# A change to a kernel

A Trainium2 kernel in raw Bass. Each change is traced through the code before it is run; then its result is given, and at the end why.

## The kernel

This version passes the check below. Parts that the changes do not touch are left out, as marked.

~~~python
from contextlib import ExitStack
import itertools
import numpy as np
import concourse.bass as bass
from concourse import mybir
F32 = mybir.dt.float32
BF16 = mybir.dt.bfloat16
I16 = mybir.dt.int16
I32 = mybir.dt.int32
ALU = mybir.AluOpType
ACT = mybir.ActivationFunctionType
AX = mybir.AxisListType
P = 128
BANK = 512
B = 8
S = 100
T = B * S
NT = -(-T // P)
TR = T - (NT - 1) * P
SE = 1444
D = 256
DC = D // P
# ... lines 23 to 26 left out
class Space:
# ... lines 28 to 34 left out
    def sb(self, name, shape, dt=F32):
        return self.ctx.enter_context(self.nc.sbuf_tensor(f"{self.stage}_{name}", shape, dt))
    def ps(self, name, shape, dt=F32):
        return self.ctx.enter_context(self.nc.psum_tensor(f"{self.stage}_{name}", shape, dt))
    def sem(self, name):
        self.sems.append(self.nc.alloc_semaphore(f"{self.stage}_{name}"))
        return self.sems[-1]
class Chain:
    def __init__(self, eng, sem, base=0):
        self.eng, self.sem, self.base, self.n = eng, sem, base, 0
# ... lines 45 to 51 left out
def token_tiles(ap):
    full = ap[0:(NT - 1) * P, :].rearrange("(n p) d -> p n d", p=P)
    return full, ap[(NT - 1) * P:T, :]
def constants(nc, ident, ones):
    with ExitStack() as ctx:
        sp = Space(nc, ctx, "const")
# ... lines 58 to 60 left out
        def _(pool):
            pool.memset(ident[:, :], 0.0).then_inc(zeroed, 1)
            pool.wait_ge(zeroed, 1)
            pool.affine_select(out=ident[:, :], in_=ident[:, :], compare_op=ALU.not_equal, fill=1.0, base=0,
                               pattern=[[-1, P]], channel_multiplier=1).then_inc(made, 1)
            pool.memset(ones[:, :], 1.0).then_inc(made, 1)
def layer_norm(nc, stage, ident, x_src, add_src, gate, x_dst, xnT, xrow=None):
    with ExitStack() as ctx:
        sp = Space(nc, ctx, stage)
# ... lines 70 to 72 left out
        add = sp.sb("add", [P, NT, D]) if add_src is not None else None
# ... lines 74 to 76 left out
        loaded, cleared, tanhed, summed = (sp.sem(n) for n in ("loaded", "cleared", "tanhed", "summed"))
        dve_own, sqrted, normed, turned, evac, stored, var_ready = (
# ... lines 79 to 139 left out
        def _(pe):
# ... lines 141 to 143 left out
            for j in range(4):
                c, n0 = j // 2, 4 * (j % 2)
                tiles = range(n0, min(n0 + 4, NT))
                for n in tiles:
                    rows = P if n < NT - 1 else TR
                    at = (n - n0) * P
# ... lines 150 to 153 left out
KC = -(-SE // P)
KR = SE - (KC - 1) * P
SOFT = float(HD) ** -0.5
def attention0(nc, ident, ones, xnT, ctxT, maskT, Wq, bq, Wk, bkT, Wv, bvT, Wo, qn_w, kn_w, out):
    G = NH // NKV
    W = G * S
    NSLOT = B * NKV
    THIRD = KC // 3
# ... lines 162 to 165 left out
    ORDER = (1, 2, 0)
    rows_of = lambda c: P if c < KC - 1 else KR
    rows_in = lambda n: P if n < NT - 1 else TR
    with ExitStack() as ctx:
        sp = Space(nc, ctx, "a0")
# ... lines 171 to 195 left out
        acc = sp.sb("acc", [P, W])
# ... lines 197 to 206 left out
        bank = [psum[:, i, :] for i in range(8)]
        OB, MB = bank[6], bank[7]
# ... lines 209 to 261 left out
        def _(pe):
# ... lines 263 to 282 left out
            def project_keys(s, turns):
                b, g = divmod(s, NKV)
                for m in turns:
                    i = ORDER[m]
                    at, w = parts[i]
# ... lines 288 to 406 left out
        def _(dve):
# ... lines 408 to 411 left out
            def shift_queries(n):
                r = rows_in(n)
                for j in range(4):
# ... lines 415 to 417 left out
                    at = slice(j * BANK, (j + 1) * BANK)
# ... lines 419 to 480 left out
            def subtract(s):
# ... lines 482 to 485 left out
                for i in range(3):
                    at = slice(THIRD * i, THIRD * (i + 1))
# ... lines 488 to 526 left out
        def _(act):
            act.wait_ge(set_up, 2)
            def square_queries(n):
                r = rows_in(n)
                for j in range(4):
                    at = slice(j * BANK, (j + 1) * BANK)
# ... lines 533 to 550 left out
            def keys(s, m):
                g = s % NKV
                i = ORDER[m]
                at, w = parts[i]
# ... lines 555 to 560 left out
            def values(s, j):
# ... lines 562 to 564 left out
                if j < 2:
                    act.copy(V[:, s % 2, 4 * j:4 * j + 4, :].rearrange("p c d -> p (c d)"), bank[j][:, :]).then_inc(v_done, 1)
                else:
                    act.copy(V[:, s % 2, 8:11, :].rearrange("p c d -> p (c d)"), bank[2][:, 0:3 * HD])
                    act.copy(V[0:KR, s % 2, 11, :], bank[2][0:KR, 3 * HD:4 * HD]).then_inc(v_done, 1)
# ... lines 570 to 576 left out
            def exponential(s, i):
                at = slice(THIRD * i, THIRD * (i + 1))
                act.wait_ge(sub_done, 3 * s + i + 1)
                act.activation(pT[:, at, :], pT[:, at, :], ACT.Exp).then_inc(exp_done, 1)
            def copy_sum(s):
# ... lines 582 to 584 left out
                act.copy(total[:, :], bank[5][:, 0:W]).then_inc(sum_copied, 1)
# ... lines 586 to 607 left out
def route(own, pe_logits, exped, logits, gate, small, top, E, index_weight):
    dve = own.eng
    G, work, prob_ = gate[:, 0], gate[:, 1], gate[:, 2]
    masks = [gate[:, 3 + i] for i in range(top)]
# ... lines 612 to 617 left out
    dve.nop().then_inc(exped[0], 1)
# ... lines 619 to 631 left out
def moe0(nc, ident, ones, xnT, xrow, gateT, wi, wo, out):
    HC = I0 // P
    W4 = 4 * CAP
    NS = 4
    with ExitStack() as ctx:
        sp = Space(nc, ctx, "m0")
        gw = sp.sb("gw", [P, DC, E0])
        before = sp.sb("before", [P, P])
        slot_no = sp.sb("slot_no", [P, CAP])
        index_weight = sp.sb("index_weight", [P, NT, E0])
        gate = sp.sb("gate", [P, 4, NT, E0])
# ... lines 643 to 653 left out
        bank = [psum[:, i, :] for i in range(8)]
# ... lines 655 to 657 left out
        (set_up, loaded, logits_ready, to_exp, exp_done, own_, masked, ranked, spread, xd_ready, xd_evac,
         dt_ready, dt_evac, h_ready, gelu_done, e_ready, e_evac, ans_ready, ans_evac, stored,
         pool_own) = (sp.sem(n) for n in names)
        w_in = [sp.sem(f"w_in{j}") for j in range(NS)]
        block = ctx.enter_context(nc.Block())
        logits = bank[0][:, 0:NT * E0].rearrange("p (n e) -> p n e", n=NT)
        ranks = bank[1][:, 0:NT * E0].rearrange("p (n e) -> p n e", n=NT)
        @block.gpsimd
        def _(pool):
            pool.memset(before[:, :], 1.0).then_inc(pool_own, 1)
            pool.iota(slot_no[:, :], [[1, CAP]], 0, 0, allow_small_or_imprecise_dtypes=True).then_inc(set_up, 1)
            pool.iota(index_weight[:, :, :], [[0, NT], [-1, E0]], E0, 0,
                      allow_small_or_imprecise_dtypes=True).then_inc(set_up, 1)
            pool.memset(gate[:, 0], 0.0).then_inc(set_up, 1)
            pool.wait_ge(pool_own, 1)
            pool.affine_select(out=before[:, :], in_=before[:, :], compare_op=ALU.is_gt, fill=0.0, base=0,
                               pattern=[[1, P]], channel_multiplier=-1).then_inc(set_up, 1)
        @block.sync
        def _(sync):
            sync.dma_start(gw[:, :, :], gateT.rearrange("(c p) e -> p c e", p=P)).then_inc(loaded, 16)
            for i in range(0, E0 // NS):
                for j in range(NS):
                    sync.wait_ge(e_ready, NS * i + j + 1)
                    sync.dma_start(wi_t[:, j, :, :],
                                   wi[NS * i + j].rearrange("(c p) n -> p c n", p=P)).then_inc(w_in[j], 16)
                    sync.dma_start(wo_t[:, j, :, :],
                                   wo[NS * i + j].rearrange("(c p) n -> p c n", p=P)).then_inc(w_in[j], 16)
            full, rest = token_tiles(out)
            sync.wait_ge(ans_evac, NT)
            sync.dma_start(full, ans[:, 0:NT - 1, :]).then_inc(stored, 16)
            sync.dma_start(rest, ans[0:TR, NT - 1, :]).then_inc(stored, 16)
            sync.wait_ge(stored, 32)
        @block.vector
        def _(dve):
            own = Chain(dve, own_)
            dve.wait_ge(set_up, 4)
            prob_, masks = route(own, logits_ready, (to_exp, exp_done), logits, gate, small, 1, E0,
                                 index_weight[:, :, :])
            mask = masks[0]
            dve.nop().then_inc(masked, 1)
# ... lines 698 to 709 left out
            for n in range(NT):
                dve.tensor_tensor(disp[:, n, :, :], slot_is[:, n, :].unsqueeze(1).to_broadcast([P, E0, CAP]),
                                  kept[:, n, :].unsqueeze(2).to_broadcast([P, E0, CAP]),
                                  ALU.mult).then_inc(spread, 1)
            for j in range(4):
                k, half = j // 2, j % 2
# ... lines 716 to 718 left out
            for e in range(E0):
                for half in range(2):
                    w = min(4, NT - 4 * half)
                    cols = min(w * P, T - 4 * P * half)
                    dve.wait_ge(dt_ready, 2 * e + half + 1)
                    dve.tensor_copy(dispT[:, e, 4 * P * half:4 * P * half + cols],
                                    bank[6 + half][0:CAP, 0:cols]).then_inc(dt_evac, 1)
# ... lines 726 to 730 left out
            for n in range(NT):
                dve.wait_ge(ans_ready, n + 1)
                dve.tensor_scalar(ans[:, n, :], bank[n % 2][:, 0:D], small[:, 4, n:n + 1], None,
                                  ALU.mult).then_inc(ans_evac, 1)
        @block.scalar
        def _(act):
            act.wait_ge(to_exp, 1)
            act.activation(gate[:, 2], gate[:, 2], ACT.Exp).then_inc(exp_done, 1)
            for i in range(0, E0 // 2):
                for j in range(2):
                    if j == 0:
                        act.wait_ge(e_ready, NS + 2 * i)
                    for half in range(2):
                        act.wait_ge(h_ready, 4 * i + 2 * j + half + 1)
                        act.activation(hid[:, j, 4 * half:4 * half + 4, :].rearrange("p c s -> p (c s)"),
                                       bank[half + 2 * j][:, 0:W4], ACT.Gelu).then_inc(gelu_done, 1)
        @block.tensor
        def _(pe):
            pe.nop().then_inc(e_ready, NS)
            pe.wait_ge(loaded, 16)
            for n in range(NT):
                rows = P if n < NT - 1 else TR
                for k in range(DC):
                    mm = pe.matmul(logits[0:rows, n, :], xnT[:, k, n * P:n * P + rows], gw[:, k, :],
                                   start=(k == 0), stop=(k == DC - 1))
            mm.then_inc(logits_ready, 1)
            pe.wait_ge(masked, 1)
            pe.wait_ge(set_up, 4)
            for n in range(NT):
                for m in range(n + 1):
                    mm = pe.matmul(ranks[:, n, :], before[:, :] if m == n else ones[:, :], gate[:, 3, m, :],
# ... lines 762 to 764 left out
            for j in range(4):
                k, half = j // 2, j % 2
                for n in range(NT):
                    rows = P if n < NT - 1 else TR
                    mm = pe.matmul(bank[2 + j][:, 0:W4], xrow[0:rows, n, k * P:(k + 1) * P],
                                   disp[0:rows, n, 4 * half:4 * half + 4, :].rearrange("p e c -> p (e c)"),
                                   start=(n == 0), stop=(n == NT - 1))
                mm.then_inc(xd_ready, 1)
            for e in range(E0):
                for half in range(2):
                    if e:
                        pe.wait_ge(dt_evac, 2 * (e - 1) + half + 1)
                    for m in range(min(4, NT - 4 * half)):
                        n = 4 * half + m
                        rows = P if n < NT - 1 else TR
                        mm = pe.transpose(bank[6 + half][0:CAP, m * P:m * P + rows], disp[0:rows, n, e, :],
                                          ident[0:rows, 0:rows])
                    mm.then_inc(dt_ready, 1)
            pe.wait_ge(xd_evac, 4)
            def pair(ii, i, p):
                for j in range(2):
                    pe.wait_ge(w_in[2 * p + j], 32 * (ii + 1))
                    for half in range(2):
                        pe.wait_ge(gelu_done, 4 * i)
                        for c in range(4):
                            for k in range(DC):
                                mm = pe.matmul(bank[half + 2 * j][:, c * CAP:(c + 1) * CAP],
                                               wi_t[:, 2 * p + j, k, (4 * half + c) * P:(4 * half + c + 1) * P],
                                               xd[:, k, bass.ds(2 * i + j, 1), :].rearrange("p a c -> p (a c)"),
                                               start=(k == 0), stop=(k == DC - 1))
                        mm.then_inc(h_ready, 1)
                for j in range(2):
                    pe.wait_ge(gelu_done, 4 * i + 2 * j + 2)
                    pe.wait_ge(e_evac, 2 * i)
                    for c in range(HC):
                        mm = pe.matmul(bank[4 + j][0:CAP, 0:D], hid[:, j, c, :], wo_t[:, 2 * p + j, c, :],
                                       start=(c == 0), stop=(c == HC - 1))
                    mm.then_inc(e_ready, 1)
            for ii in range(0, E0 // NS):
                for p in range(NS // 2):
                    pair(ii, NS // 2 * ii + p, p)
            pe.wait_ge(e_evac, E0)
            for n in range(NT):
                rows = P if n < NT - 1 else TR
                if n >= 2:
                    pe.wait_ge(ans_evac, n - 1)
                for e in range(E0):
# ... lines 812 to 945 stand in the diff
NR = 4
RK = B * SE // NR
CH = 2 * -(-RK // (2 * P))
CR = (RK - (CH - 2) * P) // 2
NM = -(-RK // BANK)
LW = RK - (NM - 1) * BANK
LN255 = float(np.log(255.0))
QT1 = T // P
NMAIN = H1 * QT1
NLEFT = H1 // 4
NTILE = NMAIN + NLEFT
def kv1(nc, ident, ones, ctxT, Wkv, bkv, k_dram, v_dram, sv_dram):
    NPAIR = CH // 2
    assert NPAIR == 2 * NM
    rows_in = lambda u: P if u < NPAIR - 1 else CR
    def keys_of(u, c):
        at = 2 * u * P
        return slice(at + c * P, at + (c + 1) * P) if u < NPAIR - 1 else slice(at + c, RK, 2)
    C = H1 * HD1
    with ExitStack() as ctx:
        sp = Space(nc, ctx, "kv")
        w = sp.sb("w", [P, DC, 2 * C])
        bias = sp.sb("bias", [P, 2 * C])
        cx = sp.sb("ctx", [P, DC, RK])
        vrow = sp.sb("vrow", [P, NR * CH, C])
        vraw = sp.sb("vraw", [P, 2, 2, C])
# ... lines 972 to 987 left out
        names = ("w_in", "cx_used", "kv_ready", "k_evac", "v_evac", "v_added", "own", "khat_done", "hi_done", "split",
                 "turned", "t_evac", "vm_ready", "vt_ready", "vd_done", "vs_ready", "stored", "id_done", "v_done", "sv_done")
        (w_in, cx_used, kv_ready, k_evac, v_evac, v_added, own_, khat_done, hi_done, split, turned, t_evac, vm_ready, vt_ready,
         vd_done, vs_ready, stored, id_done, v_done, sv_done) = (sp.sem(n) for n in names)
        passed = sp.sem("passed")
        abs_done = sp.sem("abs_done")
        cx_in = [sp.sem(f"cx_in{m}") for m in range(NM)]
        stored_k = [sp.sem(f"stored_k{i}") for i in range(2)]
        stored_v = [sp.sem(f"stored_v{i}") for i in range(2)]
        block = ctx.enter_context(nc.Block())
        width = [BANK] * (NM - 1) + [LW]
        def values_of(j):
            at = slice(j * CH, (j + 1) * CH)
            return vrow[:, at, :], vint[:, j % 2].rearrange("p h c d -> p c h d")
        @block.sync
        def _(sync):
            sync.dma_start(w[:, :, :], Wkv.rearrange("(c p) n -> p c n", p=P)).then_inc(w_in, 16)
            sync.dma_start(bias[:, :], bkv.to_broadcast([P, 2 * C])).then_inc(w_in, 16)
            def load(r, m):
                sync.wait_ge(cx_used, NM * r + m + 1)
                at = m * BANK
                sync.dma_start(cx[:, :, at:at + width[m]],
                               ctxT[:, :, bass.ds(r * RK + at, width[m])].rearrange("c p n -> p c n")
# ... lines 1011 to 1026 left out
            sync.dma_start(sv_dram.rearrange("(c p) a -> p c a", p=P), vcol[:, :, 1:2],
                           allow_slow_non_contiguous=True).then_inc(stored, 16)
            for j in range(NR):
                sync.wait_ge(v_done, j + 1)
                at = slice(j * CH, (j + 1) * CH)
                sync.dma_start(v_dram[:, :, at, :].rearrange("h p c d -> p h (c d)"),
                               vint[:, j % 2].rearrange("p h c d -> p h (c d)")).then_inc(stored_v[j % 2], 16)
            sync.wait_ge(stored, 16)
# ... lines 1035 to 1039 left out
        def _(pool):
            pool.tensor_copy(id16[:, :], ident[:, :]).then_inc(id_done, 1)
# ... lines 1042 to 1044 left out
            pool.wait_ge(w_in, 32)
# ... lines 1046 to 1054 left out
            for r in range(0, NR):
                for u in range(NPAIR):
# ... lines 1057 to 1059 left out
                    pool.tensor_tensor(v, vraw[0:n, u % 2, 0:count, :],
                                       bias[0:n, C:2 * C].unsqueeze(1).to_broadcast([n, count, C]),
                                       ALU.add).then_inc(v_added, 1)
# ... lines 1063 to 1066 left out
        def _(pe):
            pe.nop().then_inc(cx_used, NM)
            pe.wait_ge(w_in, 32)
            pe.wait_ge(id_done, 2)
            for r in range(0, NR):
# ... lines 1072 to 1081 left out
                for u in range(NPAIR):
# ... lines 1083 to 1093 left out
                    if u % 2 == 1:
                        pe.nop().then_inc(cx_used, 1)
# ... lines 1096 to 1108 left out
        def _(act):
            def out_of_psum(r, u):
# ... lines 1111 to 1115 left out
                at = (u % 2) * 2 * P
                act.copy(kT[:, m % 2, :, at:at + count * n].rearrange("p q (n c) -> p c q n", c=count),
                         tps[:, u % 2, 0:count, :, 0:n]).then_inc(t_evac, 1)
            for r in range(0, NR):
                for u in range(NPAIR):
# ... lines 1121 to 1123 left out
                    act.copy(vraw[0:n, u % 2, 0:count, :], vps[0:n, u % 2, 0:count, :]).then_inc(v_evac, 1)
# ... lines 1125 to 1133 left out
        def _(dve):
            dve.wait_ge(w_in, 32)
# ... lines 1136 to 1140 left out
            def key_range(r, last=False):
                own = Chain(dve, own_, (OWN * NPAIR) * r)
                for u in range(NPAIR):
# ... lines 1144 to 1159 left out
                    dve.tensor_tensor(by_head(kh), by_head(k_),
                                      st[:, 1, 0:H].unsqueeze(2).to_broadcast([n, H, HD1]),
                                      ALU.mult).then_inc(khat_done, 1)
# ... lines 1163 to 1176 left out
            dve.nop().then_inc(sv_done, 1)
# ... lines 1178 to 1181 left out
            dve.nop().then_inc(vd_done, 1)
            dve.wait_ge(vs_ready, 1)
            own(dve.tensor_copy(vsc[:, :], xps[:, 1, 0:C]))
            for j in range(NR):
                v, to = values_of(j)
# ... lines 1187 to 1189 left out
                dve.tensor_scalar(to, v.rearrange("p c (h d) -> p c h d", h=H1), ROUND, ROUND, ALU.add,
                                  ALU.subtract).then_inc(v_done, 1)
def q1(nc, ident, xnT, Wq, bq, q_dram, nsq_dram, nsql_dram):
    C = H1 * HD1
    scale = float(HD1) ** -0.5
    with ExitStack() as ctx:
        sp = Space(nc, ctx, "q1")
# ... lines 1197 to 1207 left out
        (w_in, q_ready, own_, rep, turned, t_evac, stored, id_done, nsq) = (
            sp.sem(n) for n in names)
        stored_q = [sp.sem(f"stored_q{i}") for i in range(2)]
        block = ctx.enter_context(nc.Block())
        rows_of = lambda n: P if n < NT - 1 else TR
# ... lines 1213 to 1231 left out
        def _(pe):
            pe.wait_ge(w_in, 32)
            for n in range(NT):
                rows = rows_of(n)
# ... lines 1236 to 1241 left out
            for q4 in range(H1 // 4):
                if q4 >= 2:
                    pe.wait_ge(t_evac, q4 - 1)
                for n in range(NT):
                    rows = rows_of(n)
# ... lines 1247 to 1258 left out
        def _(dve):
# ... lines 1260 to 1262 left out
            for n in range(NT):
                rows = rows_of(n)
# ... lines 1265 to 1282 left out
def attention1(nc, ident, q_dram, nsq_dram, nsql_dram, k_dram, v_dram, sv_dram, Wp, bp, out):
    C = H1 * HD1
    NPAIR = 6
    NB = CH // 2
    UW = (3 * BANK, RK - 3 * BANK)
    UAT = (0, 3 * BANK)
# ... lines 1289 to 1305 left out
    with ExitStack() as ctx:
        sp = Space(nc, ctx, "a1")
# ... lines 1308 to 1329 left out
        res = sc[:, 1, 0:NT * D].rearrange("p (n d) -> p n d", n=NT)
        psum = sp.ps("banks", [P, 8, BANK])
        flat = psum[:, :, :].rearrange("p b n -> p (b n)")
        OB = (6, 7)
# ... lines 1334 to 1349 left out
        def _(sync):
# ... lines 1351 to 1386 left out
            sync.dma_start(svc[:, :], sv_dram.rearrange("(c p) a -> p (c a)", p=P),
                           allow_slow_non_contiguous=True).then_inc(w_in, 16)
            for g in range(NR):
                sync.dma_start(ql[rng(g)], q_dram[:, :, QT1 * P:T].rearrange("h p t -> p h t")).then_inc(w_in, 16)
            sync.dma_start(wp[:, :, :], Wp.rearrange("(c p) n -> p c n", p=P)).then_inc(w_in, 16)
            sync.dma_start(bpb[:, :], bp.to_broadcast([P, D])).then_inc(w_in, 16)
            sync.wait_ge(set_up, 1)
# ... lines 1394 to 1404 left out
            full, rest = token_tiles(out)
            sync.wait_ge(res_done, NT)
            sync.dma_start(full, res[:, 0:NT - 1, :]).then_inc(stored, 16)
            sync.dma_start(rest, res[0:TR, NT - 1, :]).then_inc(stored, 16)
            sync.wait_ge(stored, 32)
        @block.gpsimd
        def _(pool):
            pool.memset(qb[:, 1], 0.0).then_inc(q_cleared[1], 1)
            pool.memset(pi[:, :, RK:], 0).then_inc(set_up, 1)
            for t in range(NTILE):
                for g in range(NR):
# ... lines 1416 to 1418 left out
                    pool.tensor_scalar(pt[:, g], pp[:, g].bitcast(U8).rearrange("p b (q s) -> p b s q", s=2),
                                       1.0, 0.0, ALU.mult, ALU.add).then_inc(conv_done, 1)
        @block.scalar
        def _(act):
            for t in range(NTILE):
# ... lines 1424 to 1427 left out
                for g in range(NR):
                    if t:
                        wait_apart(act, pt_in[g], 16 * t, passed)
                    act.activation(pi[:, g, 0:RK], sc[:, (NR * t + g) % NPAIR, :], ACT.Exp,
                                   bias=nb[:, t % 2:t % 2 + 1], scale=1.0,
                                   accum_out=sums[:, j % 3, order[t][2], g:g + 1]).then_inc(exp_done, 1)
        @block.vector
        def _(dve):
            dve.memset(qb[:, 0], 0.0).then_inc(q_cleared[0], 1)
            dve.wait_ge(nsq_in, 16 * 5)
            dve.tensor_scalar(sq[:, :], nsq[:, :], -1.0, None, ALU.mult).then_inc(dve_ready, 1)
# ... lines 1439 to 1442 left out
            def bias(t):
                dve.wait_ge(max_found, t + 1)
                if t >= 2:
                    dve.wait_ge(exp_done, NR * (t - 1))
                dve.tensor_scalar(nb[:, t % 2:t % 2 + 1], top[:, t % 2:t % 2 + 1], -1.0, LN255,
                                  ALU.mult, ALU.add).then_inc(bias_done, 1)
            def sum_up(j):
                dve.tensor_reduce(osc[:, 0, 0:groups[j][3]], sums[:, j % 3, 0:groups[j][3], :], AX.X, ALU.add).then_inc(o_own, 1)
# ... lines 1451 to 1453 left out
            def outputs(j):
# ... lines 1455 to 1457 left out
                if kind == "main":
                    got = psum[:, OB[j % 2], 0:QT1 * HD1].rearrange("p (t d) -> p t d", t=QT1)
                    dve.tensor_tensor(ao[:, 0:QT1, h * HD1:(h + 1) * HD1], got,
                                      osc[:, 1, :].unsqueeze(2).to_broadcast([P, QT1, HD1]), ALU.mult).then_inc(o_evac, 1)
                else:
                    for i in range(4):
                        rows, at = slice(32 * i, 32 * i + 32), (4 * h + i) * HD1
                        dve.tensor_tensor(ao[0:TR, NT - 1, at:at + HD1], psum[rows, OB[j % 2], i * HD1:(i + 1) * HD1],
                                          osc[rows, 1, 0:1].to_broadcast([TR, HD1]), ALU.mult).then_inc(o_evac, 1)
            def evacuate(t):
                j = leaves.get(t)
                for u in range(NU):
# ... lines 1470 to 1474 left out
                    dve.tensor_tensor_reduce(sc[:, (NR * t + g) % NPAIR, UAT[s]:UAT[s] + w],
                                             flat[:, s * 3 * BANK:s * 3 * BANK + w],
                                             sq[:, column[t]:column[t] + 1].to_broadcast([P, w]), 1.0, -HUGE,
                                             ALU.mult, ALU.max, mx[:, t % 2, u:u + 1]).then_inc(a_done, 1)
# ... lines 1479 to 1492 left out
            dve.wait_ge(exp_done, NR * NTILE)
# ... lines 1494 to 1496 left out
            dve.wait_ge(w_in, 16 * N_WEIGHTS)
            for j in range(4):
# ... lines 1499 to 1501 left out
                dve.tensor_scalar(aoT[:, c, n0 * P:n0 * P + w], psum[:, j, 0:w], svc[:, c:c + 1], None,
                                  ALU.mult).then_inc(aot_evac, 1)
            for n in range(NT):
                rows = P if n < NT - 1 else TR
                dve.wait_ge(res_ready, n + 1)
                dve.tensor_tensor(res[0:rows, n, :], psum[0:rows, 4 + n % 3, 0:D], bpb[0:rows, :],
                                  ALU.add).then_inc(res_done, 1)
        @block.tensor
        def _(pe):
            def keys(u):
                g, s = u // 2, u % 2
                for n in range(3):
                    at = UAT[s] + n * BANK
# ... lines 1515 to 1535 left out
            def main_values(par, qt, bank):
                at = qt * HD1
# ... lines 1538 to 1540 left out
            def weigh(what, tile, u):
                values, to = what
# ... lines 1543 to 1545 left out
                for k in range(NB):
                    blk, c = NB // 2 * s + k // 2, k % 2
                    rows = P if blk < NB - 1 else CR
# ... lines 1549 to 1552 left out
            def value_piece(k):
# ... lines 1554 to 1558 left out
                if kind == "main":
                    weigh(main_values(h % 2, qt, OB[j % 2]), t, u)
                else:
                    if u == 0:
                        pe.wait_ge(vl_in, 16 * NR * (h + 1))
                    weigh(left_values(OB[j % 2]), t, u)
            for t in range(NTILE):
# ... lines 1566 to 1570 left out
                else:
                    pe.wait_ge(w_in, 16 * N_WEIGHTS)
# ... lines 1573 to 1580 left out
            for j in range(4):
                c, n0 = j // 2, 4 * (j % 2)
                for n in range(n0, min(n0 + 4, NT)):
                    rows = P if n < NT - 1 else TR
                    at = (n - n0) * P
                    mm = pe.transpose(psum[:, j, at:at + rows], ao[0:rows, n, c * P:(c + 1) * P], ident[0:rows, 0:rows])
                mm.then_inc(aot_ready, 1)
            pe.wait_ge(aot_evac, 4)
            for n in range(NT):
                rows = P if n < NT - 1 else TR
                if n >= 3:
                    pe.wait_ge(res_done, n - 2)
                for c in range(DC):
                    mm = pe.matmul(psum[0:rows, 4 + n % 3, 0:D], aoT[:, c, n * P:n * P + rows], wp[:, c, :],
                                   start=(c == 0), stop=(c == DC - 1))
                mm.then_inc(res_ready, 1)
def build_program(nc, a, out):
    def dram(name, shape, dt=F32):
        return nc.dram_tensor(name, shape, dt, kind="Internal").ap()
    xa, xb, xc = (dram(f"x_{n}", (T, D)) for n in "abc")
    add0, add1, add2, add3 = (dram(f"add_{n}", (T, D)) for n in range(4))
    q_dram = dram("q_int", (H1, 2 * HD1, T), F16)
    nsq_dram, nsql_dram = dram("q_scale", (P, NMAIN)), dram("q_scale_last", (TR, H1))
    k_dram = dram("k_split", (H1, P, RK), F16)
    v_dram = dram("v_int", (H1, P, NR * CH, HD1), BF16)
    sv_dram = dram("v_scale", (H1 * HD1, 1))
    with ExitStack() as ctx:
        sp = Space(nc, ctx, "all")
        ident, ones, xnT = sp.sb("ident", [P, P]), sp.sb("ones", [P, P]), sp.sb("xnT", [P, DC, T])
        constants(nc, ident, ones)
        layer_norm(nc, "ln0", ident, a["x"], None, None, None, xnT)
        attention0(nc, ident, ones, xnT, a["ctxT"], a["maskT"], a["Wq0"], a["bq0"], a["Wk0"], a["bk0T"], a["Wv0"],
                   a["bv0T"], a["Wo0"], a["qn_w"], a["kn_w"], add0.rearrange("(b s) d -> b s d", b=B))
        with nc.sbuf_tensor("all_xrow", [P, NT, D], F32) as xrow:
            layer_norm(nc, "ln1", ident, a["x"], add0, a["g_xattn"][0:1, 0:1], xa, xnT, xrow)
            moe0(nc, ident, ones, xnT, xrow, a["gateT0"], a["wi0"], a["wo0"], add1)
        layer_norm(nc, "ln2", ident, xa, add1, a["g_ffn"][0:1, 0:1], xb, xnT)
        kv1(nc, ident, ones, a["ctxT"], a["Wkv1"], a["bkv1"], k_dram, v_dram, sv_dram)
# ... lines 1619 to 1634 stand in the diff
        "maskT": i["mask_1xSxS2_ff0"].reshape(S, SE).T,
        "g_xattn": row(i["g_xattn"]), "g_ffn": row(i["g_ffn"]),
        "Wq0": i["L0_xattn_Wq"], "bq0": row(i["L0_xattn_bq"]), "Wk0": i["L0_xattn_Wk"], "bk0T": i["L0_xattn_bk"].reshape(NKV, HD).T,
        "Wv0": i["L0_xattn_Wv"], "bv0T": i["L0_xattn_bv"].reshape(NKV, HD).T, "Wo0": i["L0_xattn_Wo"],
        "qn_w": col(i["L0_xattn_qn_w"]), "kn_w": col(i["L0_xattn_kn_w"]),
        "gateT0": i["L0_ffn_gate_weight"].T, "wi0": i["L0_ffn_wi"], "wo0": i["L0_ffn_wo"],
        "Wq1": i["L1_xattn_Wq"], "bq1": row(i["L1_xattn_bq"]), "Wkv1": i["L1_xattn_Wkv"],
        "bkv1": row(i["L1_xattn_bkv"]), "Wp1": i["L1_xattn_Wp"], "bp1": row(i["L1_xattn_bp"]),
        "gateT1": i["L1_ffn_Wr"].T, "Wgu1": gate_up, "Wd1": down,
    }
def kernel(**inputs):
    import concourse.bacc as bacc
    from concourse.bass_utils import run_bass_kernel_spmd
    arrays = {n: np.ascontiguousarray(v) for n, v in lay_out({k: np.asarray(v) for k, v in inputs.items()}).items()}
    nc = bacc.Bacc("TRN2", target_bir_lowering=False, num_devices=1)
    args = {n: nc.dram_tensor(f"in_{n}", v.shape, mybir.dt.from_np(v.dtype), kind="ExternalInput").ap()
            for n, v in arrays.items()}
    out = nc.dram_tensor("out", (T, D), F32, kind="ExternalOutput").ap()
    build_program(nc, args, out)
    r = run_bass_kernel_spmd(nc, [{f"in_{n}": v for n, v in arrays.items()}], core_ids=[0])
    return r.results[0]["out"].reshape(B, S, D)
~~~

## The check

Each version is built for the chip and then run in the instruction-level simulator with its race detector on. The run must end, and the outputs must be finite and agree with the reference within bounds. A version can fail by a data race, a semaphore race, a deadlock, NaN or inf, wrong values, a read of memory that it has not written, or a refusal by the build. The simulator fills memory that was never written with NaN and refuses most reads of bytes that still belong to an earlier tile.

## Change 1, to the kernel above

~~~diff
--- before.py
+++ after.py
@@ -812,134 +812,159 @@
                     mm = pe.matmul(bank[n % 2][0:rows, 0:D], dispT[:, e, n * P:n * P + rows], eo[:, e, :],
                                    start=(e == 0), stop=(e == E0 - 1))
                 mm.then_inc(ans_ready, 1)
-E1, F1, FC1 = 8, 176, 88
-NX1 = E1 + 2
+E1, F1, FS1 = 8, 176, 352
+NROUT = E1 * F1 // P
+NCH1 = -(-(E1 * F1 + FS1) // P)
 TH = T // 2
-def moe1(nc, xnT, WrT, Wgu, Wd, out):
-    FN = F1 // FC1
+def moe1(nc, ident, xnT, WrT, Wgu, Wd, out):
+    ORDER = list(range(NROUT, NCH1)) + list(range(NROUT))
+    STEPS = [(c, half) for c in ORDER for half in range(2)]
+    NSH = 2 * (NCH1 - NROUT)
+    TURN_AT = NSH - 2
+    GROUPS = (0, 32, 64)
+    assert NROUT * P == E1 * F1
+    rows_of = lambda n: P if n < NT - 1 else TR
     with ExitStack() as ctx:
         sp = Space(nc, ctx, "m1")
         gw = sp.sb("gw", [P, DC, E1])
         index_weight = sp.sb("index_weight", [P, NT, E1])
         gate = sp.sb("gate", [P, 5, NT, E1])
-        weight = sp.sb("weight", [P, NT, NX1])
-        wcol = sp.sb("wcol", [P, 2, NT])
         small = sp.sb("small", [P, 6, NT])
-        wgu = sp.sb("wgu", [P, 2, DC, 2, F1])
-        wd = sp.sb("wd", [FC1, 2, FN, D])
-        silu = sp.sb("silu", [FC1, 2, TH])
-        gu = sp.sb("gu", [FC1, FN, T])
-        acc = sp.sb("acc", [P, NT, D])
+        wtok = sp.sb("wtok", [P, NT, E1])
+        part = sp.sb("part", [P, 3, NT, E1], BF16)
+        wrow = sp.sb("wrow", [P, NT, 96])
+        owner32 = sp.sb("owner32", [E1, E1 * F1])
+        owner = sp.sb("owner", [96, E1 * F1], BF16)
+        wT = sp.sb("wT", [96, T], BF16)
+        wgu = sp.sb("wgu", [P, NCH1, DC, 2, P])
+        wd = sp.sb("wd", [P, NCH1, D])
+        silu = sp.sb("silu", [P, 2, TH])
+        gu = sp.sb("gu", [P, NCH1, T])
+        res = sp.sb("res", [P, NT, D])
         psum = sp.ps("banks", [P, 8, BANK])
         bank = [psum[:, i, :] for i in range(8)]
-        names = ("set_up", "loaded", "logits_ready", "to_exp", "exp_done", "own", "w_in0", "w_in1", "g_ready", "u_ready",
-                 "silu_done", "gu_done", "o_ready", "o_done", "wcol_in", "stored", "weighted")
-        (set_up, loaded, logits_ready, to_exp, exp_done, own_, w_in0, w_in1, g_ready, u_ready, silu_done, gu_done,
-         o_ready, o_done, wcol_in, stored, weighted) = (sp.sem(n) for n in names)
-        w_in = (w_in0, w_in1)
-        logits = bank[0][:, 0:NT * E1].rearrange("p (n e) -> p n e", n=NT)
-        NQ = FN * 2
+        GB, UB, WB, OB = bank[0:2], bank[2:4], bank[4:6], bank[6:8]
+        names = ("set_up", "pool_own", "loaded", "logits_ready", "to_exp", "exp_done", "own", "w_split", "w_turned", "wT_done",
+                 "wd_in", "g_ready", "u_ready", "w_ready", "silu_done", "gu_done", "gw_done", "o_ready", "o_done", "stored")
+        (set_up, pool_own, loaded, logits_ready, to_exp, exp_done, own_, w_split, w_turned, wT_done,
+         wd_in, g_ready, u_ready, w_ready, silu_done, gu_done, gw_done, o_ready, o_done, stored) = (sp.sem(n) for n in names)
+        wgu_in = [sp.sem(f"wgu_in{c}") for c in range(NCH1)]
+        logits = OB[0][:, 0:NT * E1].rearrange("p (n e) -> p n e", n=NT)
         block = ctx.enter_context(nc.Block())
         @block.gpsimd
         def _(pool):
             pool.iota(index_weight[:, :, :], [[0, NT], [-1, E1]], E1, 0,
                       allow_small_or_imprecise_dtypes=True).then_inc(set_up, 1)
             pool.memset(gate[:, 0], 0.0).then_inc(set_up, 1)
-            pool.memset(weight[:, :, E1:NX1], 1.0).then_inc(set_up, 1)
-            pool.memset(acc[:, :, :], 0.0).then_inc(set_up, 1)
+            pool.memset(wrow[:, :, :], 0.0).then_inc(set_up, 1)
+            pool.memset(owner32[:, :], 1.0).then_inc(pool_own, 1)
+            pool.memset(owner[:, :], 0.0).then_inc(pool_own, 1)
+            pool.wait_ge(pool_own, 2)
+            pool.affine_select(out=owner32[:, :], in_=owner32[:, :], compare_op=ALU.is_ge, fill=0.0, base=0,
+                               pattern=[[1, E1 * F1]], channel_multiplier=-F1).then_inc(pool_own, 1)
+            pool.wait_ge(pool_own, 3)
+            pool.affine_select(out=owner32[:, :], in_=owner32[:, :], compare_op=ALU.is_ge, fill=0.0, base=F1 - 1,
+                               pattern=[[-1, E1 * F1]], channel_multiplier=F1).then_inc(pool_own, 1)
+            pool.wait_ge(pool_own, 4)
+            for p in GROUPS:
+                pool.tensor_copy(owner[p:p + E1, :], owner32[:, :]).then_inc(set_up, 1)
         @block.sync
         def _(sync):
             sync.dma_start(gw[:, :, :], WrT.rearrange("(c p) e -> p c e", p=P)).then_inc(loaded, 16)
-            for i in range(0, NX1 // 2):
-                for j in range(2):
-                    sync.wait_ge(o_ready, 2 * NT * i + NT * j)
-                    sync.dma_start(wgu[:, j], Wgu[2 * i + j]).then_inc(w_in[j], 16)
-                    sync.dma_start(wd[:, j], Wd[2 * i + j]).then_inc(w_in[j], 16)
-            full, rest = token_tiles(out)
-            sync.wait_ge(o_done, NT * NX1)
-            sync.dma_start(full, acc[:, 0:NT - 1, :]).then_inc(stored, 16)
-            sync.dma_start(rest, acc[0:TR, NT - 1, :]).then_inc(stored, 16)
-            sync.wait_ge(stored, 32)
+            for c in ORDER:
+                sync.dma_start(wgu[:, c], Wgu[c]).then_inc(wgu_in[c], 16)
+            sync.dma_start(wd[:, :, :], Wd.rearrange("c p d -> p c d")).then_inc(wd_in, 16)
+            for n in range(NT):
+                sync.wait_ge(o_done, n + 1)
+                sync.dma_start(out[n * P:n * P + rows_of(n), :], res[0:rows_of(n), n, :]).then_inc(stored, 16)
+            sync.wait_ge(stored, 16 * NT)
         @block.scalar
         def _(act):
             act.wait_ge(to_exp, 1)
             act.activation(gate[:, 2], gate[:, 2], ACT.Exp).then_inc(exp_done, 1)
-            for i in range(0, NX1 // 2):
-                for j in range(2):
-                    for q in range(NQ):
-                        m = NQ * j + q
-                        act.wait_ge(g_ready, 2 * NQ * i + m + 1)
-                        if m >= 2:
-                            act.wait_ge(gu_done, 2 * NQ * i + m - 1)
-                        else:
-                            act.wait_ge(gu_done, 2 * NQ * i)
-                        act.activation(silu[:, q % 2, :], bank[q % 2][0:FC1, 0:TH], ACT.Silu).then_inc(silu_done, 1)
+            for i in range(len(STEPS)):
+                act.wait_ge(g_ready, i + 1)
+                if i >= 2:
+                    act.wait_ge(gu_done, i - 1)
+                act.activation(silu[:, i % 2, :], GB[i % 2][:, 0:TH], ACT.Silu).then_inc(silu_done, 1)
+                if i == TURN_AT:
+                    act.wait_ge(w_turned, 1)
+                    for half in range(2):
+                        at = half * 4 * P
+                        w = min(4 * P, T - at)
+                        act.copy(wT[:, at:at + w], OB[half][0:96, 0:w]).then_inc(wT_done, 1)
         @block.vector
         def _(dve):
             own = Chain(dve, own_)
-            dve.wait_ge(set_up, 4)
+            dve.wait_ge(set_up, 3)
             prob_, masks = route(own, logits_ready, (to_exp, exp_done), logits, gate, small, 2, E1,
                                  index_weight[:, :, :])
             own(dve.tensor_tensor(masks[0], masks[0], masks[1], ALU.add))
-            dve.tensor_tensor(weight[:, :, 0:E1], prob_, masks[0], ALU.mult).then_inc(weighted, 1)
-            dve.wait_ge(weighted, 1)
-            for i in range(0, NX1 // 2):
-                dve.wait_ge(o_done, 2 * NT * i)
-                dve.tensor_copy(wcol[:, :, :], weight[:, :, bass.ds(2 * i, 2)].rearrange("p n e -> p e n")
-                                ).then_inc(wcol_in, 1)
-                for j in range(2):
-                    for q in range(NQ):
-                        c, half = q // 2, q % 2
-                        m = NQ * j + q
-                        dve.wait_ge(silu_done, 2 * NQ * i + m + 1)
-                        dve.wait_ge(u_ready, 2 * NQ * i + m + 1)
-                        if q == 0:
-                            dve.wait_ge(o_ready, 2 * NT * i + NT * (j + 1))
-                        dve.tensor_tensor(gu[:, c, half * TH:(half + 1) * TH], silu[:, q % 2, :],
-                                          bank[2 + q % 2][0:FC1, 0:TH], ALU.mult).then_inc(gu_done, 1)
-                    if j == 0:
-                        dve.wait_ge(wcol_in, i + 1)
-                    for n in range(NT):
-                        rows = P if n < NT - 1 else TR
-                        dve.wait_ge(o_ready, 2 * NT * i + NT * (j + 1) + n + 1)
-                        if j:
-                            dve.wait_ge(o_done, 2 * NT * i + n + 1)
-                        dve.scalar_tensor_tensor(out=acc[0:rows, n, :], in0=bank[4 + n % 4][0:rows, 0:D],
-                                                 scalar=wcol[0:rows, j, n:n + 1], in1=acc[0:rows, n, :],
-                                                 op0=ALU.mult, op1=ALU.add).then_inc(o_done, 1)
+            own(dve.tensor_tensor(wtok[:, :, :], prob_, masks[0], ALU.mult))
+            for i, p in enumerate(GROUPS):
+                own(dve.tensor_copy(part[:, i], wtok[:, :, :]))
+                own(dve.tensor_copy(wrow[:, :, p:p + E1], part[:, i]))
+                if i < 2:
+                    own(dve.tensor_tensor(wtok[:, :, :], wtok[:, :, :], part[:, i], ALU.subtract))
+            dve.nop().then_inc(w_split, 1)
+            for i, (c, half) in enumerate(STEPS):
+                to = gu[:, c, half * TH:(half + 1) * TH]
+                dve.wait_ge(silu_done, i + 1)
+                dve.wait_ge(u_ready, i + 1)
+                dve.tensor_tensor(to, silu[:, i % 2, :], UB[i % 2][:, 0:TH], ALU.mult).then_inc(gu_done, 1)
+                if i >= NSH:
+                    dve.wait_ge(gu_done, i + 1)
+                    dve.wait_ge(w_ready, i - NSH + 1)
+                    dve.tensor_tensor(to, to, WB[i % 2][:, 0:TH], ALU.mult).then_inc(gw_done, 1)
+            for n in range(NT):
+                rows = rows_of(n)
+                dve.wait_ge(o_ready, n + 1)
+                dve.tensor_copy(res[0:rows, n, :], OB[n % 2][0:rows, 0:D]).then_inc(o_done, 1)
         @block.tensor
         def _(pe):
-            pe.nop().then_inc(o_ready, NT)
             pe.wait_ge(loaded, 16)
             for n in range(NT):
-                rows = P if n < NT - 1 else TR
+                rows = rows_of(n)
                 for k in range(DC):
                     mm = pe.matmul(logits[0:rows, n, :], xnT[:, k, n * P:n * P + rows], gw[:, k, :],
                                    start=(k == 0), stop=(k == DC - 1))
             mm.then_inc(logits_ready, 1)
-            pe.wait_ge(to_exp, 1)
-            for i in range(0, NX1 // 2):
-                for j in range(2):
-                    pe.wait_ge(w_in[j], 32 * (i + 1))
-                    for q in range(NQ):
-                        c, half = q // 2, q % 2
-                        m = NQ * j + q
-                        for which, ready in ((0, g_ready), (1, u_ready)):
-                            pe.wait_ge(gu_done, 2 * NQ * i + max(m - 1, 0))
-                            for k in range(DC):
-                                mm = pe.matmul(bank[2 * which + q % 2][0:FC1, 0:TH],
-                                               wgu[:, j, k, which, c * FC1:(c + 1) * FC1],
-                                               xnT[:, k, half * TH:(half + 1) * TH],
-                                               start=(k == 0), stop=(k == DC - 1))
-                            mm.then_inc(ready, 1)
-                    pe.wait_ge(gu_done, 2 * NQ * i + NQ * (j + 1))
+            for i, (c, half) in enumerate(STEPS):
+                if half == 0:
+                    pe.wait_ge(wgu_in[c], 16)
+                for which, to, ready, used in ((0, GB, g_ready, silu_done), (1, UB, u_ready, gu_done)):
+                    if i >= 2:
+                        pe.wait_ge(used, i - 1)
+                    for k in range(DC):
+                        mm = pe.matmul(to[i % 2][:, 0:TH], wgu[:, c, k, which, :], xnT[:, k, half * TH:(half + 1) * TH],
+                                       start=(k == 0), stop=(k == DC - 1))
+                    mm.then_inc(ready, 1)
+                if i == TURN_AT:
+                    pe.wait_ge(w_split, 1)
                     for n in range(NT):
-                        rows = P if n < NT - 1 else TR
-                        pe.wait_ge(o_done, 2 * NT * i + max(NT * j + n - 3, 0))
-                        for c in range(FN):
-                            mm = pe.matmul(bank[4 + n % 4][0:rows, 0:D], gu[:, c, n * P:n * P + rows],
-                                           wd[:, j, c, :], start=(c == 0), stop=(c == FN - 1))
-                        mm.then_inc(o_ready, 1)
+                        rows = rows_of(n)
+                        mm = pe.transpose(OB[n // 4][0:96, (n % 4) * P:(n % 4) * P + rows], wrow[0:rows, n, :],
+                                          ident[0:rows, 0:rows])
+                    mm.then_inc(w_turned, 1)
+                if i >= NSH:
+                    if i == NSH:
+                        pe.wait_ge(wT_done, 2)
+                        pe.wait_ge(set_up, 6)
+                    if i >= NSH + 2:
+                        pe.wait_ge(gw_done, i - NSH - 1)
+                    pe.matmul(WB[i % 2][:, 0:TH], owner[:, c * P:(c + 1) * P], wT[:, half * TH:(half + 1) * TH],
+                              start=True, stop=True).then_inc(w_ready, 1)
+            pe.wait_ge(wd_in, 16)
+            pe.wait_ge(gu_done, len(STEPS))
+            pe.wait_ge(gw_done, len(STEPS) - NSH)
+            for n in range(NT):
+                rows = rows_of(n)
+                if n >= 2:
+                    pe.wait_ge(o_done, n - 1)
+                for c in range(NCH1):
+                    mm = pe.matmul(OB[n % 2][0:rows, 0:D], gu[:, c, n * P:n * P + rows], wd[:, c, :],
+                                   start=(c == 0), stop=(c == NCH1 - 1))
+                mm.then_inc(o_ready, 1)
 H1, HD1 = 16, 16
 F16 = mybir.dt.float16
 U8 = mybir.dt.uint8
@@ -1619,16 +1644,16 @@
         q1(nc, ident, xnT, a["Wq1"], a["bq1"], q_dram, nsq_dram, nsql_dram)
         attention1(nc, ident, q_dram, nsq_dram, nsql_dram, k_dram, v_dram, sv_dram, a["Wp1"], a["bp1"], add2)
         layer_norm(nc, "ln3", ident, xb, add2, a["g_xattn"][0:1, 1:2], xc, xnT)
-        moe1(nc, xnT, a["gateT1"], a["Wgu1"], a["Wd1"], add3)
+        moe1(nc, ident, xnT, a["gateT1"], a["Wgu1"], a["Wd1"], add3)
         layer_norm(nc, "end", ident, xc, add3, a["g_ffn"][0:1, 1:2], out, None)
 def lay_out(i):
     row = lambda v: v.reshape(1, -1)
     col = lambda v: v.reshape(-1, 1)
-    gate = np.concatenate([i["L1_ffn_Wg"], i["L1_ffn_Wsg"].reshape(2, F1, D)])
-    up = np.concatenate([i["L1_ffn_Wu"], i["L1_ffn_Wsu"].reshape(2, F1, D)])
-    gate_up = np.stack([gate, up], 1).reshape(NX1, 2, F1, DC, P).transpose(0, 4, 3, 1, 2)
-    down = np.concatenate([i["L1_ffn_Wd"], i["L1_ffn_Wsd"].reshape(D, 2, F1).transpose(1, 0, 2)])
-    down = down.reshape(NX1, D, F1 // FC1, FC1).transpose(0, 3, 2, 1)
+    pad = np.zeros((NCH1 * P - E1 * F1 - FS1, D), np.float32)
+    rows = lambda routed, shared: np.concatenate([routed.reshape(E1 * F1, D), shared, pad]).reshape(NCH1, P, D)
+    gate, up = rows(i["L1_ffn_Wg"], i["L1_ffn_Wsg"]), rows(i["L1_ffn_Wu"], i["L1_ffn_Wsu"])
+    gate_up = np.stack([gate, up]).reshape(2, NCH1, P, DC, P).transpose(1, 4, 3, 0, 2)
+    down = rows(i["L1_ffn_Wd"].transpose(0, 2, 1), i["L1_ffn_Wsd"].T)
     return {
         "x": i["x"].reshape(T, D),
         "ctxT": i["ctx_2048"].reshape(B * SE, DC, P).transpose(1, 2, 0),
~~~

### Trace

1. The hunks in order.
- Constants: FS1=352, NROUT=1408/128=11, NCH1=ceil(1760/128)=14. FC1 and NX1 go.
- moe1 preamble: ORDER=11,12,13,0..10; STEPS has 28 entries; NSH=6; TURN_AT=4.
- Buffers: new wtok, part, wrow, owner32, owner, wT, res; resized wgu, wd, silu, gu; weight, wcol, acc go.
- Banks: GB 0-1, UB 2-3, WB 4-5, OB 6-7. Logits move from bank 0 to bank 6.
- Semaphores: 20 named ones plus 14 `wgu_in`.
- Pool builds owner; sync loads by chunk and stores by tile; ACT, DVE and PE loops are rewritten.
- `lay_out` packs rows by chunk; the call gains `ident`.

2. Packing. Do the host rows match the device slices? `rows` gives 1408+352+32 zero rows = 1792 = 14*128. `gate_up` goes (2,14,128,2,128) to (14, d, DC, 2, f), and `wgu[:, c]` is [P,DC,2,P]. The former `reshape(D, 2, F1).transpose(1, 0, 2)` numbered shared column s*176+f, the order of `Wsd.T`. `Wd.transpose(0, 2, 1)` gives expert, f, d, matching the gate rows. Chunk 13's pad has gate=up=0 and a zero down row, so it contributes 0. Shapes agree, given a two-dimensional Wsg, whose declaration is not printed.

3. Space per partition. wgu 28672, wd 14336, gu 44800, res 7168, owner32 5632, owner 2816, silu 3200, wrow 2688, wT 1600, small ones about 2100: about 113 KB, far from the limit. PSUM is still eight banks.

4. Pool. `pool_own` reaches 2 after both memsets, 3 and 4 after the two selects, each waited for. The first select keeps j-176p>=0, the second 175-j+176p>=0, so row p is 1 exactly on its own 176 columns. The wait for 4 also covers the zeroing of owner, so copies into partitions 0, 32 and 64 follow the memset. Those copies shift partitions from start 0 to quadrant starts; whether Pool's copy may do so, the Trainium skill does not say directly. The starts are 32-aligned and only 8 partitions wide. Nothing printed forbids it.

5. Can `dve.wait_ge(set_up, 3)` be met by the wrong increments? The first three are the iota, the gate memset and the wrow memset. The three copies come only after three further Pool waits on the same queue. The Trainium skill's PSUM page states that the GpSimdE queue is strict FIFO, so 3 means wrow is zeroed. PE's wait for 6 means all copies are done.

6. Split on DVE. `own(tensor_copy(part[:, i]))`, then the copy into wrow, then `wtok - part`, each through Chain. Chain's body is left out; route and the earlier code use it for dependent operations in the same way. After three bf16 parts, the sum recovers about 24 bits. The nop for `w_split` follows an `own` call; if `own` waits, as the existing `dve.nop().then_inc(masked, 1)` use needs, wrow has landed. The mixed-dtype operands sit in SBUF starting at partition 0. wrow columns 8..31, 40..63 and 72..95 hold the memset's zeros.

7. Removed `pe.wait_ge(to_exp, 1)`: it kept bank 0's logits from being overwritten. Logits now sit in bank 6. The first steps write banks 0-3; bank 6 is next written by the transposes, after `w_split`, hence after route. The removal loses nothing.

8. Transposes at i=4. n=0..3 fill OB[0] columns 0..511; n=4,5,6 fill OB[1] 0..255 and 256..287, the last with rows=32. ACT copies 512 and then 288 columns on partitions 0..95, all written. wrow rows 32..127 of tile 6 are not read. The output is fp32, and the values are bf16-exact, so the cast to wT is exact.

9. PE against the others, first trips. i=0,1: no bank wait. i=2: `silu_done`>=1, `gu_done`>=1. DVE gives gu only after the split, which needs logits and exp; ACT runs exp before its silu loop. Is there a cycle at i=4? ACT does silu 4, then waits `w_turned`; PE issues G4 and U4, waits `w_split`, then transposes, none of which needs silu 5. It closes.

10. i=6: G needs `silu_done`>=5, already given before ACT's turn wait. U needs `gu_done`>=5. Then wT_done 2 and set_up 6; W6 into WB[0]; DVE step 6 waits `w_ready` 1. i=8: `gw_done`>=1, the product of step 6, frees WB[0]. i=27: `gw_done`>=20, which is step 25, the previous user of WB[1]. The indices hold.

11. silu slots: ACT step i waits `gu_done`>=i-1, the reader of step i-2. GB[i%2] waits the ACT read of i-2; UB[i%2] the DVE read of i-2. At no time do two engines touch one of these banks unordered.

12. Same-engine product: the second `tensor_tensor` on `to` waits `gu_done` i+1, so the read follows the write's completion; the Trainium skill's VectorE page warns that this needs a semaphore. Each product has one PSUM input only.

13. W matmul: owner[0:96, c*128..] bf16 by wT[0:96, 400] bf16; output [128,400] fp32 in one bank. The sum over the three groups gives the token weight of row f's expert. c runs 0..10 here, so owner columns stay below 1408.

14. Tail. PE waits `gu_done` 28 and `gw_done` 22 = 28-6, so every chunk is final. OB[0] was last read by ACT, covered by `wT_done` 2. n>=2 waits `o_done` n-1, the copy of n-2. DVE copies only the written rows; sync stores tile n after `o_done` n+1 and ends at 112. Each weight chunk has its own semaphore, and wd waits 16.

15. Semaphore count: 34 here against 17 before. kv1 prints at least 26 of its own, and Space keeps a list; its release is left out, so no total can be formed.

16. Forecast: no ordering or index fault appears. The riskiest access is the reuse of OB[0] for logits, transposes and outputs, closed by `pe.wait_ge(w_split, 1)` and `pe.wait_ge(wT_done, 2)`. The residual doubt is Pool's partition-shifting copy and Chain's unseen body. A pass is expected.

Verdict before the run: it passes the check (chance of passing: 83 in 100).

### Result

The version passed the check. It also gave the right result on a Trainium2 chip.

## Why change 1 passed

A near version failed with a semaphore race:

~~~text
SemaphoreRace: PE (I-33857) waits for semaphore $110 m1_wgu_in >= 16, which can be met by SP (I-33495) (incremented it to 16) and also by SP (I-33503) (incremented it to 144): on hardware the wait may pass after either.
~~~

From that version to this one:

~~~diff
--- before.py
+++ after.py
@@ -846,7 +846,8 @@
         GB, UB, WB, OB = bank[0:2], bank[2:4], bank[4:6], bank[6:8]
         names = ("set_up", "pool_own", "loaded", "logits_ready", "to_exp", "exp_done", "own", "w_split", "w_turned", "wT_done",
-                 "wgu_in", "wd_in", "g_ready", "u_ready", "w_ready", "silu_done", "gu_done", "gw_done", "o_ready", "o_done", "stored")
+                 "wd_in", "g_ready", "u_ready", "w_ready", "silu_done", "gu_done", "gw_done", "o_ready", "o_done", "stored")
         (set_up, pool_own, loaded, logits_ready, to_exp, exp_done, own_, w_split, w_turned, wT_done,
-         wgu_in, wd_in, g_ready, u_ready, w_ready, silu_done, gu_done, gw_done, o_ready, o_done, stored) = (sp.sem(n) for n in names)
+         wd_in, g_ready, u_ready, w_ready, silu_done, gu_done, gw_done, o_ready, o_done, stored) = (sp.sem(n) for n in names)
+        wgu_in = [sp.sem(f"wgu_in{c}") for c in range(NCH1)]
         logits = OB[0][:, 0:NT * E1].rearrange("p (n e) -> p n e", n=NT)
         block = ctx.enter_context(nc.Block())
@@ -872,5 +873,5 @@
             sync.dma_start(gw[:, :, :], WrT.rearrange("(c p) e -> p c e", p=P)).then_inc(loaded, 16)
             for c in ORDER:
-                sync.dma_start(wgu[:, c], Wgu[c]).then_inc(wgu_in, 16)
+                sync.dma_start(wgu[:, c], Wgu[c]).then_inc(wgu_in[c], 16)
             sync.dma_start(wd[:, :, :], Wd.rearrange("c p d -> p c d")).then_inc(wd_in, 16)
             for n in range(NT):
@@ -931,5 +932,5 @@
             for i, (c, half) in enumerate(STEPS):
                 if half == 0:
-                    pe.wait_ge(wgu_in, 16 * (i // 2 + 1))
+                    pe.wait_ge(wgu_in[c], 16)
                 for which, to, ready, used in ((0, GB, g_ready, silu_done), (1, UB, u_ready, gu_done)):
                     if i >= 2:
~~~

The easiest place to break was the weight loading. Fourteen `sync.dma_start(wgu[:, c], Wgu[c])` go out with no wait between them, and PE must know that one particular chunk has landed. The passing version gives each chunk its own semaphore, `wgu_in = [sp.sem(f"wgu_in{c}") for c in range(NCH1)]`, so `pe.wait_ge(wgu_in[c], 16)` can be met by one DMA only.

The near version put all fourteen on one `wgu_in` and waited for `16 * (i // 2 + 1)`. The message shows the first such wait, `>= 16`, met by I-33495 (to 16) or I-33503 (to 144); 144 is nine increments, so the two stand eight loads apart if numbered consecutively. The rule is in the message and in the Trainium skill's DMA page: engines finish independently, so with DMAs in flight on one semaphore a later one's increments can fill an earlier one's count. PE could then read a chunk not fully landed.

The OB banks are kept by `w_split`, `wT_done` and `o_done`; the in-place product by `dve.wait_ge(gu_done, i + 1)`.

The trace in hindsight. The forecast was right. Step 14 decided it in passing: "Each weight chunk has its own semaphore". It gave no reason, and step 16 named OB[0] instead as the riskiest access.

Step 9's "i=2: `silu_done`>=1, `gu_done`>=1" recounts correctly: the code waits `used, i - 1`, which is 1. Step 10's 5, 1 and 20 recount correctly, as do step 14's 28, 22 and 112 and step 15's 34 against 17.

The pass settles in the simulator, and the correct result on the chip, the doubts on Pool's partition-shifting copies and semaphore space. Steps 6 and 15 rested on left-out lines, Chain's and Space's bodies.

To carry over. When a change issues several DMAs ahead without waits, check that each wait for one of them has a semaphore that no DMA outside its count increments, unless that increment is ordered after the wait or after the increments the wait counts.
